# A change to a kernel

A Trainium2 kernel in raw Bass. Each change is traced through the code before it is run; then its result is given, and at the end why.

## The inputs

From the reference program:

~~~python
kernel_name = 'mk_vit_tower_postln_d1_tok_img1024_r4_00a1e9'
~~~

The reference program's inputs, by name, type and shape:

~~~text
x: float32 [8, 3, 256, 256]
L0_tok_scharr: float32 [2, 1, 3, 3]
L0_attn_A_log: float32 [64]
L0_attn_D: float32 [256]
L0_attn_C_re: float32 [256, 64]
L0_attn_C_im: float32 [256, 64]
L0_attn_log_dt: float32 [256]
L0_ffn_Wr1: float32 [256, 64]
L0_ffn_br1: float32 [64]
L0_ffn_Wr2: float32 [64, 8]
L0_ffn_br2: float32 [8]
L0_ffn_Ws1: float32 [256, 1024]
L0_ffn_bs1: float32 [1024]
L0_ffn_Ws2: float32 [1024, 256]
L0_ffn_bs2: float32 [256]
L0_ffn_We1: float32 [8, 256, 1024]
L0_ffn_be1: float32 [8, 1024]
L0_ffn_We2: float32 [8, 1024, 256]
L0_ffn_be2: float32 [8, 256]
~~~

## The kernel

This version passes the check below. Parts that the changes do not touch are left out, as marked.

~~~python
from contextlib import ExitStack
import concourse.bass as bass
import numpy as np
from concourse import mybir
F32 = mybir.dt.float32
F32R = mybir.dt.float32r
I32 = mybir.dt.int32
U32 = mybir.dt.uint32
ALU = mybir.AluOpType
ACT = mybir.ActivationFunctionType
X = mybir.AxisListType.X
P = 128
B, COLORS, L, M = 8, 3, 256, 256
LH = L // P
TILES = B * LH
PAIRS = B // 2
W2 = 2 * M
N_STATE = 64
MP = M // 2
Q = 32
NB = L // Q
GRAY = (0.2989, 0.587, 0.114)
EPS = 1e-5
TOKENS = B * L
E, K_TOP = 8, 2
I, IC = 1024, 8
PAIRS1 = IC // 2
R1 = M // 4
T = 256
SHARED = TOKENS // T
SLOTS = K_TOP * TOKENS // T + E - 1
SLOTS += SLOTS % 2
GR = 8
SMALL = 9 * P + E * E
ZPARTS = 12
SOFT, SOFT2 = 4, 21
def shape_constants():
    pos, freq = np.arange(P)[:, None], np.arange(P)[None, :]
    def waves(n, k):
        ang = np.pi * (n * (2 * k + 1) % (4 * P)) / (2 * P)
        return [np.cos(ang), -np.sin(ang)]
    behind = [w * (pos > 0) for w in waves(pos - P, freq)]
    inverse = [w / P for w in waves(freq, pos)]
    dft = np.stack(waves(pos, freq) + behind + inverse, 1)
    row, col = pos, freq
    bands = [(row - col == dy - 1) for dy in range(3)]
    ramp = np.broadcast_to(col, (P, P))
    seam = np.zeros((P, 2, P))
    seam[0:3, 0, P - 1] = 1
    seam[3:6, 1, 0] = 1
    upto = np.broadcast_to((np.arange(E)[None, :] <= np.arange(E)[:, None]).reshape(1, -1), (P, E * E))
    small = np.concatenate([np.stack(bands + [row == col, row < col, np.ones((P, P)), ramp], 1).reshape(P, -1),
                            seam.reshape(P, -1), upto], 1)
    return np.ascontiguousarray(dft.reshape(P, -1), np.float32), np.ascontiguousarray(small, np.float32)
def front(nc, A, keep):
    hln, xT, scratch = keep["hln"], keep["xT"], keep["scratch"]
    small, eps_t, bank, wr1, br1 = keep["small"], keep["eps"], keep["bank"], keep["wr1"], keep["br1"]
    BAND = [small[:, i * P:(i + 1) * P] for i in range(3)]
    IDENT = small[:, 3 * P:4 * P]
    RAMP = small[:, 6 * P:7 * P]
    SEAM = [small[0:6, (7 + i) * P:(8 + i) * P] for i in range(2)]
    with ExitStack() as ctx:
        def sb(name, shape, dt=F32):
            return ctx.enter_context(nc.sbuf_tensor(name, shape, dt))
        def sem(name):
            return ctx.enter_context(nc.semaphore(name))
        NX = 3
# ... lines 68 to 82 left out
        far = sb("far", [P, MP, NB])
        c_in = sb("c_in", [P, 2, N_STATE])
        d_row = sb("d_row", [1, M])
        zero = sb("zero", [P, SLOTS * T * M // P // ZPARTS])
        taps_k = sb("taps_k", [P, LH, M])
        kf = sb("kf", [P, 2, 3, M])
        prod = sb("prod", [P, 3, 2, 2, W2])
        spec = sb("spec", [P, 3, 2, W2])
        stats = sb("stats", [P, TILES, 6])
        mv = sb("mv", [P, TILES, 2])
        sd = sb("sd", [P, TILES])
        rstd = sb("rstd", [P, TILES])
# ... lines 95 to 104 left out
        s_rows = [sem(f"s_rows{i}") for i in range(PAIRS)]
# ... lines 106 to 114 left out
        s_y = sem("s_y")
        s_stat, s_mv, s_sd, s_rstd = sem("s_stat"), sem("s_mv"), sem("s_sd"), sem("s_rstd")
        s_ln = sem("s_ln")
        s_xt, s_xtc = sem("s_xt"), sem("s_xtc")
        s_r1 = sem("s_r1")
        s_early = keep["s_early"]
        EDGE = [bank[0], bank[1]]
        YB = [bank[2], bank[3]]
        KFB = YB
        SPECTRA = keep["psum"][:, 4:8, :]
        KSUM = [bank[4 + i] for i in range(4)]
# ... lines 126 to 162 left out
        def _(pool):
            pool.memset(gray[:, :, :, 0:1], 0.0).then_inc(s_pad, 1)
            pool.memset(gray[:, :, :, M + 1:M + 2], 0.0).then_inc(s_pad, 1)
            pool.memset(c_decay, 0.0).then_inc(s_cz, 1)
            pool.memset(eps_t[:], EPS).then_inc(s_pad, 1)
            pool.memset(zero[:], 0.0).then_inc(s_pad, 1)
            def sum_filters(n):
                g, lh = n // 2, n % 2
                pool.wait_ge(s_abs, 2 * n + 2)
                pool.tensor_tensor(h[:, lh, g, :], half_abs[:, lh, 0, :], half_abs[:, lh, 1, :],
                                   ALU.add).then_inc(s_h, 1)
            def sum_products(g):
                for k in range(3):
                    pool.wait_ge(s_prod, 6 * g + 2 * k + 2)
                    if g and k == 0:
                        pool.wait_ge(s_y, LH * g)
                    pool.tensor_tensor(spec[:, k, 0, :], prod[:, k, 0, 0, :], prod[:, k, 0, 1, :],
                                       ALU.subtract).then_inc(s_diff, 1)
                    pool.tensor_tensor(spec[:, k, 1, :], prod[:, k, 1, 0, :], prod[:, k, 1, 1, :],
                                       ALU.add).then_inc(s_diff, 1)
                pool.wait_ge(s_diff, 6 * g + 6)
                pool.tensor_tensor(spec[:, 2], spec[:, 1], spec[:, 2], ALU.add).then_inc(s_spec, 1)
            sum_filters(0)
            sum_filters(1)
            sum_filters(2)
            sum_filters(3)
            for g in range(PAIRS):
                sum_products(g)
                if g + 2 < PAIRS:
                    sum_filters(2 * g + 4)
                    sum_filters(2 * g + 5)
# ... lines 194 to 212 left out
            def gray_first(b):
                act.wait_ge(s_image[b % NX], 16 * (b // NX + 1))
                act.activation(gray[:, :, b, 1:M + 1], image[:, b % NX, 0], ACT.Copy,
                               scale=GRAY[0]).then_inc(s_gray1, 1)
# ... lines 217 to 326 left out
            def transposes(g):
                pe.wait_ge(s_ln, g + 1)
                for c in range(2):
                    for t in range(4):
                        mm = pe.transpose(YB[c][:, t * P:(t + 1) * P], hln[:, 4 * g + t, c * P:(c + 1) * P], IDENT)
                    mm.then_inc(s_xt, 1)
# ... lines 333 to 477 left out
def experts(nc, A, keep, out):
    hln, xT, small, eps_t, bank = (keep[k] for k in ("hln", "xT", "small", "eps", "bank"))
# ... lines 480 to 482 left out
    BEFORE, ONES, RAMP = small[:, 4 * P:5 * P], small[:, 5 * P:6 * P], small[:, 6 * P:7 * P]
    IDENT = small[:, 3 * P:4 * P]
    UPTO = small[:, 9 * P:9 * P + E * E].rearrange("p (e f) -> p e f", f=E)
    with ExitStack() as ctx:
        def sb(name, shape, dt=F32):
            return ctx.enter_context(nc.sbuf_tensor(name, shape, dt))
        def sem(name):
            return ctx.enter_context(nc.semaphore(name))
# ... lines 491 to 493 left out
        w2_hi, w2_lo = sb("w2_hi", [P, 2, IC, M], F32R), sb("w2_lo", [P, 2, IC, M], F32R)
        x_hi, x_lo = sb("x_hi", [P, 2, 2, T], F32R), sb("x_lo", [P, 2, 2, T], F32R)
        h1 = keep["scratch"][:].rearrange("p (a t) -> p a t", t=T)
        rows = keep["scratch"][:].rearrange("p (n m) -> p n m", m=M)
        h1_hi, h1_lo = sb("h1_hi", [P, 2, IC, T], F32R), sb("h1_lo", [P, 2, IC, T], F32R)
        xs = sb("xs", [P, 2, 2, M])
        acc = sb("acc", [P, TILES, M])
        y = sb("y", [P, 2, 2, M])
        def rt(name, shape=(P, TILES, E), dt=F32):
            return sb(name, list(shape), dt)
        logit, eq, key, rank = rt("logit"), rt("eq"), rt("key"), rt("rank")
        pick = [rt("pick0"), rt("pick1")]
        best = [rt("best0", (P, TILES)), rt("best1", (P, TILES))]
        both = rt("both")
        col, col2 = rt("col", (P, TILES)), rt("col2", (P, TILES))
        gate_w = rt("gate_w", (P, 2, TILES))
# ... lines 510 to 515 left out
        stats, mv = sb("stats2", [P, TILES, 6]), sb("mv2", [P, TILES, 2])
        sd, rstd = sb("sd2", [P, TILES]), sb("rstd2", [P, TILES])
        s_logit = sem("s_logit")
        s_b1t, s_b1c = sem("s_b1t"), sem("s_b1c")
        s_soft = sem("s_soft")
        s_ro = sem("s_ro")
        s_picked = sem("s_picked")
        s_rank = sem("s_rank")
        s_pos = sem("s_pos")
        s_acc0 = sem("s_acc0")
        s_scat = sem("s_scat")
        s_w1h, s_w1l, s_w2h, s_w2l = sem("s_w1h"), sem("s_w1l"), sem("s_w2h"), sem("s_w2l")
        s_xs = [sem("s_xs0"), sem("s_xs1")]
        s_xt, s_xh, s_xl = sem("s_xt2"), sem("s_xh"), sem("s_xl")
        s_bias = sem("s_bias")
        s_g1, s_silu, s_hhi, s_hlo, s_g2 = sem("s_g1"), sem("s_silu"), sem("s_hhi"), sem("s_hlo"), sem("s_g2")
        s_y = sem("s_y2")
        s_store = [sem("s_store0"), sem("s_store1")]
        s_rows = [sem(f"s_rows2_{i}") for i in range(GR)]
        s_mix, s_used = sem("s_mix"), sem("s_used")
        s_st, s_mv, s_sd, s_rstd, s_fin = sem("s_st2"), sem("s_mv2"), sem("s_sd2"), sem("s_rstd2"), sem("s_fin")
        s_out = sem("s_out")
        G2 = [bank[4], bank[5]]
        XB, RB = bank[6], bank[7]
        xs_d, ys_d = A["xs_d"], A["ys_d"]
        block = ctx.enter_context(nc.Block())
        @block.sync
        def _(sp):
            def load_w1(v, e):
                sp.wait_ge(s_w1l, v)
                sp.dma_start(raw1[:], A["W1"][e].rearrange("(c p) i -> p c i", p=P)).then_inc(s_raw1, 16)
            def load_w2(v, e):
                sp.wait_ge(s_w2l, v)
                sp.dma_start(raw2[:], A["W2"][e].rearrange("(a p) c -> p a c", p=P)).then_inc(s_raw2, 16)
            def load_x(s, par, first=False):
                if not first:
                    sp.wait_ge(s_xt, s - 1)
                sp.dma_start(xs[:, par], xs_d[bass.ds(s * T, T), :].rearrange("(j p) c -> p j c", p=P)
                             ).then_inc(s_xs[par], 16)
            def store_y(s, par):
                sp.wait_ge(s_y, SHARED + s + 1)
                sp.dma_start(ys_d[bass.ds(s * T, T), :].rearrange("(j p) c -> p j c", p=P), y[:, par]
                             ).then_inc(s_store[par], 16)
            def expert_of(s):
                return sp.value_load(slot_e[0:1, bass.ds(s, 1)], min_val=0, max_val=E - 1)
            def slot(s, par, static=True):
                if not static or s + 1 < SLOTS:
                    load_w1(s + 2, expert_of(s + 1))
                    load_x(s + 1, 1 - par, first=static and s == 0)
                load_w2(s + 1, expert_of(s))
                if not static or s >= 2:
                    store_y(s - 2, par)
            sp.wait_ge(s_pos, 1)
            load_w1(1, expert_of(0))
            sp.wait_ge(s_scat, 16 * 2 * TILES)
            load_x(0, 0, first=True)
            slot(0, 0)
            slot(1, 1)
            with sp.Fori(2, SLOTS - 3, 2) as s:
                slot(s, 0, static=False)
                slot(s + 1, 1, static=False)
            for s in range(SLOTS - 2, SLOTS):
                slot(s, s % 2)
            store_y(SLOTS - 2, 0)
            store_y(SLOTS - 1, 1)
            for q in range(4):
                sp.wait_ge(s_fin, q + 1)
                sp.dma_start(out[2 * q:2 * q + 2].rearrange("b (h p) m -> p (b h) m", p=P),
                             acc[:, 4 * q:4 * q + 4, :]).then_inc(s_out, 16)
            sp.wait_ge(s_out, 64)
        @block.gpsimd
        def _(pool):
            for t in range(0, TILES, 4):
                pool.tensor_tensor(acc[:, t:t + 4, :], hln[:, t:t + 4, :],
                                   b2_rows[:, E:E + 1, :].broadcast_to([P, 4, M]), ALU.add).then_inc(s_acc0, 1)
            pool.wait_ge(s_pos, 1)
            for t in range(TILES):
                for k in range(2):
                    pool.indirect_dma_start(xs_d, bass.IndirectOffsetOnAxis(ap=pos[:, k, t:t + 1].bitcast(U32), axis=0),
                                            hln[:, t, :], None).then_inc(s_scat, 16)
            def lo(u, par):
                for j in range(PAIRS1):
                    pool.wait_ge(s_hhi, PAIRS1 * u + j + 1)
                    pool.tensor_tensor(h1_lo[:, par, 2 * j:2 * j + 2, :], h1[:, 2 * j:2 * j + 2, :],
                                       h1_hi[:, par, 2 * j:2 * j + 2, :].bitcast(F32), ALU.subtract).then_inc(s_hlo, 1)
            with pool.Fori(SHARED, SHARED + SLOTS - 1, 2) as u:
                lo(u, 0)
                lo(u + 1, 1)
            for par in range(2):
                pool.wait_ge(s_store[par], 16 * (SLOTS // 2))
            for n in range(2 * TILES):
                if n >= GR:
                    pool.wait_ge(s_mix, n - GR + 1)
                pool.indirect_dma_start(rows[:, n % GR, :], None, ys_d,
                                        bass.IndirectOffsetOnAxis(ap=pos[:, n % 2, n // 2:n // 2 + 1].bitcast(U32), axis=0)
                                        ).then_inc(s_rows[n % GR], 16)
        @block.scalar
        def _(act):
            def w1h(v, par, first=False):
                act.wait_ge(s_raw1, 16 * v + 16)
                if not first:
                    act.wait_ge(s_g1, PAIRS1 * (v + SHARED - 2))
                act.activation(w1_hi[:, par], raw1[:], ACT.Copy).then_inc(s_w1h, 1)
            def w2h(v, par, first=False):
                act.wait_ge(s_raw2, 16 * v + 16)
                if not first:
                    act.wait_ge(s_g2, v + SHARED - 2)
                act.activation(w2_hi[:, par], raw2[:], ACT.Copy).then_inc(s_w2h, 1)
            def xh(u, par, shared, first=False):
                if not first:
                    act.wait_ge(s_g1, PAIRS1 * (u - 1))
                if shared:
                    src = xT[:, :, bass.ds(u * T, T)]
                else:
                    act.wait_ge(s_xt, u - SHARED + 1)
                    src = XB.rearrange("p (c t) -> p c t", c=2)
                act.activation(x_hi[:, par], src, ACT.Copy).then_inc(s_xh, 1)
            def silu(u, par, pairs, bias, shared, first=False):
                for j in pairs:
                    act.wait_ge(s_g1, PAIRS1 * u + j + 1)
                    if not first:
                        act.wait_ge(s_hlo, PAIRS1 * (u - 1) + j + 1)
                    for a in range(2):
                        ic = 2 * j + a
                        ins = act.activation(h1[:, ic, :], bank[j][:, a * T:(a + 1) * T], ACT.Silu,
                                             bias=bias[:, ic:ic + 1])
                    ins.then_inc(s_silu, 1)
                    if shared:
                        act.wait_ge(s_silu, PAIRS1 * u + j + 1)
                        act.activation(h1_hi[:, par, 2 * j:2 * j + 2, :], h1[:, 2 * j:2 * j + 2, :], ACT.Copy
                                       ).then_inc(s_hhi, 1)
            def shared_unit(u, par, first=False):
                b = b1T[:, E * IC:(E + 1) * IC]
                if not first:
                    act.wait_ge(s_g2, u - 1)
                silu(u, par, range(PAIRS1), b, True, first)
            def slot(u, par, last=False):
                s = u - SHARED
                e = act.value_load(slot_e[0:1, bass.ds(s, 1)], min_val=0, max_val=E - 1)
                act.activation(b1_now[:, par, :], b1T[:, bass.ds(e * IC, IC)], ACT.Copy).then_inc(s_bias, 1)
                act.wait_ge(s_bias, s + 1)
                silu(u, par, (0, 1), b1_now[:, par, :], False)
                if not last:
                    w1h(s + 2, par)
                silu(u, par, (2, 3), b1_now[:, par, :], False)
                if not last:
                    xh(u + 1, 1 - par, False)
                w2h(s + 1, 1 - par)
            w1h(0, 0, first=True)
            xh(0, 0, True, first=True)
            xh(1, 1, True, first=True)
            act.wait_ge(s_b1t, 1)
            act.activation(b1T[:], XB[:, 0:(E + 1) * IC], ACT.Copy).then_inc(s_b1c, 1)
            w2h(0, 0, first=True)
            act.wait_ge(s_ro, SOFT)
            act.activation(logit[:], logit[:], ACT.Exp).then_inc(s_soft, 1)
            act.wait_ge(s_ro, SOFT2)
            act.activation(col2[:], col2[:], ACT.Exp, scale=0.5).then_inc(s_soft, 1)
            act.wait_ge(s_pos, 1)
            act.wait_ge(s_b1c, 1)
            shared_unit(0, 0, first=True)
            with act.Fori(1, SHARED - 2, 2) as u:
                shared_unit(u, 1)
                xh(u + 1, 0, True)
                shared_unit(u + 1, 0)
                xh(u + 2, 1, True)
            shared_unit(SHARED - 1, 1)
            w1h(1, 1, first=True)
            xh(SHARED, 0, False)
            with act.Fori(SHARED, SHARED + SLOTS - 3, 2) as u:
                slot(u, 0)
                slot(u + 1, 1)
            slot(SHARED + SLOTS - 2, 0)
            slot(SHARED + SLOTS - 1, 1, last=True)
            for q in range(4):
                act.wait_ge(s_mv, 4 * q + 4)
                act.activation(sd[:, 4 * q:4 * q + 4], mv[:, 4 * q:4 * q + 4, 1], ACT.Sqrt,
                               bias=eps_t[:, 0:1]).then_inc(s_sd, 1)
        @block.tensor
        def _(pe):
            def g1(u, par, wpar, version, first=False):
                pe.wait_ge(s_w1l, version + 1)
                pe.wait_ge(s_xl, u + 1)
                for j in range(PAIRS1):
                    if not first:
                        pe.wait_ge(s_silu, PAIRS1 * (u - 1) + j + 1)
                    for a in range(2):
                        i0 = (2 * j + a) * P
                        parts = [(w, x) for w, x in ((w1_hi, x_hi), (w1_hi, x_lo), (w1_lo, x_hi))]
                        for n, (w, x) in enumerate(parts):
                            for c in range(2):
                                mm = pe.matmul(bank[j][:, a * T:(a + 1) * T], w[:, wpar, c, i0:i0 + P],
                                               x[:, par, c, :], start=(n == 0 and c == 0), stop=(n == 2 and c == 1))
                    mm.then_inc(s_g1, 1)
            def g2(u, par, wpar, version, first=False):
                pe.wait_ge(s_w2l, version + 1)
                if not first:
                    pe.wait_ge(s_y, u - 1)
                pe.wait_ge(s_hlo, PAIRS1 * u + PAIRS1)
                for j in range(2):
                    for ic in range(IC):
                        for n, (h, w) in enumerate(((h1_hi, w2_hi), (h1_hi, w2_lo), (h1_lo, w2_hi))):
                            mm = pe.matmul(G2[par][:, j * M:(j + 1) * M], h[:, par, ic, j * P:(j + 1) * P],
                                           w[:, wpar, ic, :], start=(ic == 0 and n == 0), stop=(ic == IC - 1 and n == 2))
                mm.then_inc(s_g2, 1)
            def transposes(s, par, count, first=False):
                pe.wait_ge(s_xs[par], count)
                if not first:
                    pe.wait_ge(s_xl, SHARED + s)
                for c in range(2):
                    for j in range(2):
                        mm = pe.transpose(XB[:, c * T + j * P:c * T + (j + 1) * P],
                                          xs[:, par, j, c * P:(c + 1) * P], IDENT)
                mm.then_inc(s_xt, 1)
            def slot(s, par, static=True):
                g1(SHARED + s, par, 1 - par, s + 1)
                if not static or s + 1 < SLOTS:
                    transposes(s + 1, 1 - par, 8 * s + (16 if par == 0 else 24))
                if static and s == 0:
                    g2(SHARED - 1, 1, 0, 0)
                else:
                    g2(SHARED + s - 1, 1 - par, par, s)
            pe.transpose(XB[:, 0:(E + 1) * IC], b1_in[:], IDENT[0:(E + 1) * IC, 0:(E + 1) * IC]).then_inc(s_b1t, 1)
            pe.wait_ge(keep["s_relu"], PAIRS)
            for t in range(TILES):
                mm = pe.matmul(RB[:, t * E:(t + 1) * E], r1T[:, t * P:(t + 1) * P], wr2[:], start=True, stop=True)
# ... lines 742 to 751 left out
            g2(0, 0, 0, 0, first=True)
            g1(2, 0, 0, 0)
            g2(1, 1, 0, 0, first=True)
            with pe.Fori(3, SHARED - 2, 2) as u:
                g1(u, 1, 0, 0)
                g2(u - 1, 0, 0, 0)
                g1(u + 1, 0, 0, 0)
                g2(u, 1, 0, 0)
            g1(SHARED - 1, 1, 0, 0)
            transposes(0, 0, 16, first=True)
            g2(SHARED - 2, 0, 0, 0)
            slot(0, 0)
            slot(1, 1)
            with pe.Fori(2, SLOTS - 3, 2) as s:
                slot(s, 0, static=False)
                slot(s + 1, 1, static=False)
            slot(SLOTS - 2, 0)
            slot(SLOTS - 1, 1)
            g2(SHARED + SLOTS - 1, 1, 0, SLOTS)
        @block.vector
        def _(dve):
            done = [0]
            def step(ins):
                done[0] += 1
                ins.then_inc(s_ro, 1)
                dve.wait_ge(s_ro, done[0])
            def w1l(v, par):
                dve.wait_ge(s_w1h, v + 1)
                dve.tensor_tensor(w1_lo[:, par], raw1[:], w1_hi[:, par].bitcast(F32), ALU.subtract).then_inc(s_w1l, 1)
            def w2l(v, par):
                dve.wait_ge(s_w2h, v + 1)
                dve.tensor_tensor(w2_lo[:, par], raw2[:], w2_hi[:, par].bitcast(F32), ALU.subtract).then_inc(s_w2l, 1)
            def xl(u, par, shared):
                dve.wait_ge(s_xh, u + 1)
                src = xT[:, :, bass.ds(u * T, T)] if shared else XB.rearrange("p (c t) -> p c t", c=2)
                dve.tensor_tensor(x_lo[:, par], src, x_hi[:, par].bitcast(F32), ALU.subtract).then_inc(s_xl, 1)
            def h1l(u, par, pairs):
                for j in pairs:
                    dve.wait_ge(s_hhi, PAIRS1 * u + j + 1)
                    dve.tensor_tensor(h1_lo[:, par, 2 * j:2 * j + 2, :], h1[:, 2 * j:2 * j + 2, :],
                                      h1_hi[:, par, 2 * j:2 * j + 2, :].bitcast(F32), ALU.subtract).then_inc(s_hlo, 1)
            def h1h(u, par, pairs):
                dve.wait_ge(s_g2, u - 1)
                for j in pairs:
                    dve.wait_ge(s_silu, PAIRS1 * u + j + 1)
                    dve.tensor_copy(h1_hi[:, par, 2 * j:2 * j + 2, :], h1[:, 2 * j:2 * j + 2, :]).then_inc(s_hhi, 1)
            def y_shared(u, par):
                dve.wait_ge(s_g2, u + 1)
                dve.tensor_tensor(acc[:, bass.ds(2 * u, 2), :], G2[par].rearrange("p (j c) -> p j c", j=2),
                                  acc[:, bass.ds(2 * u, 2), :], ALU.add).then_inc(s_y, 1)
            def y_slot(s, par, first=False):
                dve.wait_ge(s_g2, SHARED + s + 1)
                if not first:
                    dve.wait_ge(s_store[par], 8 * s - 8 * par)
                e = dve.value_load(slot_e[0:1, bass.ds(s, 1)], min_val=0, max_val=E - 1)
                dve.tensor_tensor(y[:, par], G2[par].rearrange("p (j c) -> p j c", j=2),
                                  b2_rows[:, bass.ds(e, 1), :].broadcast_to([P, 2, M]), ALU.add).then_inc(s_y, 1)
            def slot(s, par, static=True):
                if static and s < 2:
                    y_shared(SHARED + s - 2, par)
                else:
                    y_slot(s - 2, par, first=static and s < 4)
                h1h(SHARED + s, par, (0, 1))
                last = static and s == SLOTS - 1
                if not last:
                    w1l(s + 2, par)
                h1h(SHARED + s, par, (2, 3))
                if not last:
                    xl(SHARED + s + 1, 1 - par, False)
                w2l(s + 1, 1 - par)
            def over(ap, n):
                return ap.unsqueeze(2).broadcast_to([P, TILES, n])
            def tiles_of(ap):
                return ap.unsqueeze(1).broadcast_to([P, TILES, E])
            w1l(0, 0)
            xl(0, 0, True)
            xl(1, 1, True)
            dve.wait_ge(s_logit, 1)
            step(dve.tensor_tensor(logit[:], RB[:, 0:128].rearrange("p (t e) -> p t e", e=E), tiles_of(br2[:]), ALU.add))
            step(dve.tensor_scalar(rev[:], RAMP[:, 0:E], -1.0, float(E), ALU.mult, ALU.add))
# ... lines 832 to 846 left out
            step(dve.tensor_tensor(both[:], pick[0][:], pick[1][:], ALU.add))
            step(dve.tensor_reduce(n_exp[:], both[:].rearrange("p t e -> p e t"), X, ALU.add))
            dve.engine_nop().then_inc(s_picked, 1)
            step(dve.tensor_tensor(col2[:], best[1][:], best[0][:], ALU.subtract))
            assert done[0] == SOFT2
            dve.wait_ge(s_soft, 2)
            step(dve.tensor_scalar(col[:], col2[:], 1.0, None, ALU.add))
            step(dve.reciprocal(gate_w[:, 0, :], col[:]))
            step(dve.tensor_tensor(gate_w[:, 1, :], col2[:], gate_w[:, 0, :], ALU.mult))
            dve.wait_ge(s_rank, 1)
            step(dve.tensor_copy(n_exp[:], RB[:, 256:256 + E]))
            step(dve.tensor_scalar(end_e[:], RAMP[:, 0:E], float(T), None, ALU.mult))
# ... lines 859 to 872 left out
            step(dve.tensor_reduce(slot_f[:], cmp[:, 0:SLOTS, :], X, ALU.add))
            step(dve.tensor_scalar(slot_f[:], slot_f[:], float(E - 1), None, ALU.min))
            dve.tensor_copy(slot_e[:], slot_f[:]).then_inc(s_pos, 1)
            dve.wait_ge(s_acc0, 4)
            h1l(0, 0, range(PAIRS1))
            w2l(0, 0)
            h1l(1, 1, range(PAIRS1))
            xl(2, 0, True)
            y_shared(0, 0)
            h1l(2, 0, range(PAIRS1))
            xl(3, 1, True)
            with dve.Fori(3, SHARED - 2, 2) as u:
                y_shared(u - 2, 1)
                h1l(u, 1, range(PAIRS1))
                xl(u + 1, 0, True)
                y_shared(u - 1, 0)
                h1l(u + 1, 0, range(PAIRS1))
                xl(u + 2, 1, True)
            y_shared(SHARED - 3, 1)
            h1l(SHARED - 1, 1, range(PAIRS1))
            w1l(1, 1)
            xl(SHARED, 0, False)
            for s in range(4):
                slot(s, s % 2)
            with dve.Fori(4, SLOTS - 3, 2) as s:
                slot(s, 0, static=False)
                slot(s + 1, 1, static=False)
            for s in range(SLOTS - 2, SLOTS):
                slot(s, s % 2)
            y_slot(SLOTS - 2, 0)
            y_slot(SLOTS - 1, 1)
            for q in range(4):
                for t in range(4 * q, 4 * q + 4):
                    for k in range(2):
                        n = 2 * t + k
                        dve.wait_ge(s_rows[n % GR], 16 * (n // GR + 1))
                        if k:
                            dve.wait_ge(s_mix, n)
                        dve.scalar_tensor_tensor(acc[:, t, :], rows[:, n % GR, :], gate_w[:, k, t:t + 1],
                                                 acc[:, t, :], ALU.mult, ALU.add).then_inc(s_mix, 1)
                for t in range(4 * q, 4 * q + 4):
                    dve.wait_ge(s_mix, 2 * t + 2)
                    dve.bn_stats(stats[:, t, :], acc[:, t, :]).then_inc(s_st, 1)
                for t in range(4 * q, 4 * q + 4):
                    dve.wait_ge(s_st, t + 1)
                    dve.bn_aggr(mv[:, t, :], stats[:, t, :]).then_inc(s_mv, 1)
                dve.wait_ge(s_sd, q + 1)
                dve.reciprocal(rstd[:, 4 * q:4 * q + 4], sd[:, 4 * q:4 * q + 4]).then_inc(s_rstd, 1)
                dve.wait_ge(s_rstd, q + 1)
                for t in range(4 * q, 4 * q + 4):
                    ts = dve.tensor_scalar(acc[:, t, :], acc[:, t, :], mv[:, t, 0:1], rstd[:, t:t + 1],
                                           ALU.subtract, ALU.mult)
                ts.then_inc(s_fin, 1)
def build(nc, A, out):
    with ExitStack() as ctx:
        def sb(name, shape, dt=F32):
            return ctx.enter_context(nc.sbuf_tensor(name, shape, dt))
        keep = {"hln": sb("hln", [P, TILES, M]), "xT": sb("xT", [P, 2, TOKENS]),
                "small": sb("small", [P, SMALL]), "eps": sb("eps", [P, 1]),
                "raw1": sb("raw1", [P, 2, I]), "raw2": sb("raw2", [P, IC, M]),
                "scratch": sb("scratch", [P, TOKENS]), "wr1": sb("wr1", [P, 2, R1]), "br1": sb("br1", [R1, 1]),
                "wr2": sb("wr2", [R1, E]), "br2": sb("br2", [P, E]), "b1_in": sb("b1_in", [(E + 1) * IC, P]),
                "b2_rows": sb("b2_rows", [P, E + 1, M])}
        keep["psum"] = ctx.enter_context(nc.psum_tensor("psum", [P, 8, 512], F32))[:]
        keep["bank"] = [keep["psum"][:, i, :] for i in range(8)]
        for n in ("s_raw1", "s_raw2", "s_zero", "s_early", "s_relu"):
            keep[n] = ctx.enter_context(nc.semaphore(n))
        front(nc, A, keep)
        experts(nc, A, keep, out)
def kernel(**inputs):
# ... lines 943 to 952 left out
    arrays, A = {}, {}
    for n, a in tables.items():
        arrays[f"in_{n}_dram"] = np.ascontiguousarray(a)
        A[n] = nc.dram_tensor(f"in_{n}_dram", a.shape, mybir.dt.from_np(a.dtype), kind="ExternalInput").ap()
    for n in ("xs_d", "ys_d"):
        A[n] = nc.dram_tensor(n, (SLOTS * T, M), F32, kind="Internal").ap()
    out = nc.dram_tensor("out_dram", (B, L, M), F32, kind="ExternalOutput").ap()
    build(nc, A, out)
    r = run_bass_kernel_spmd(nc, [arrays], core_ids=[0])
    return r.results[0]["out_dram"]
~~~

## The check

Each version is built for the chip and then run in the instruction-level simulator with its race detector on. The run must end, and the outputs must be finite and agree with the reference within bounds. A version can fail by a data race, a semaphore race, a deadlock, NaN or inf, wrong values, a read of memory that it has not written, or a refusal by the build. The simulator fills memory that was never written with NaN and refuses most reads of bytes that still belong to an earlier tile.

## Change 1, to the kernel above

~~~diff
--- before.py
+++ after.py
@@ -28,12 +28,16 @@
 R1 = M // 4
 T = 256
 SHARED = TOKENS // T
+FIRST = SHARED // 2
 SLOTS = K_TOP * TOKENS // T + E - 1
-SLOTS += SLOTS % 2
+LAST = FIRST + SLOTS
+UNITS = SHARED + SLOTS
+assert SLOTS % 2 == 1 and FIRST % 2 == 0
 GR = 8
 SMALL = 9 * P + E * E
+XS_ROWS = (SLOTS + 1) * T
 ZPARTS = 12
-SOFT, SOFT2 = 4, 21
+SOFT, GAP = 4, 21
 def shape_constants():
     pos, freq = np.arange(P)[:, None], np.arange(P)[None, :]
     def waves(n, k):
@@ -83,7 +87,7 @@
         far = sb("far", [P, MP, NB])
         c_in = sb("c_in", [P, 2, N_STATE])
         d_row = sb("d_row", [1, M])
-        zero = sb("zero", [P, SLOTS * T * M // P // ZPARTS])
+        zero = sb("zero", [P, XS_ROWS * M // P // ZPARTS])
         taps_k = sb("taps_k", [P, LH, M])
         kf = sb("kf", [P, 2, 3, M])
         prod = sb("prod", [P, 3, 2, 2, W2])
@@ -494,11 +498,11 @@
         w2_hi, w2_lo = sb("w2_hi", [P, 2, IC, M], F32R), sb("w2_lo", [P, 2, IC, M], F32R)
         x_hi, x_lo = sb("x_hi", [P, 2, 2, T], F32R), sb("x_lo", [P, 2, 2, T], F32R)
         h1 = keep["scratch"][:].rearrange("p (a t) -> p a t", t=T)
-        rows = keep["scratch"][:].rearrange("p (n m) -> p n m", m=M)
         h1_hi, h1_lo = sb("h1_hi", [P, 2, IC, T], F32R), sb("h1_lo", [P, 2, IC, T], F32R)
-        xs = sb("xs", [P, 2, 2, M])
+        rows = sb("rows", [P, GR, M])
+        xs = rows[:, 0:4, :].rearrange("p (a j) m -> p a j m", a=2)
+        y = rows[:, 4:8, :].rearrange("p (a j) m -> p a j m", a=2)
         acc = sb("acc", [P, TILES, M])
-        y = sb("y", [P, 2, 2, M])
         def rt(name, shape=(P, TILES, E), dt=F32):
             return sb(name, list(shape), dt)
         logit, eq, key, rank = rt("logit"), rt("eq"), rt("key"), rt("rank")
@@ -538,6 +542,7 @@
         G2 = [bank[4], bank[5]]
         XB, RB = bank[6], bank[7]
         xs_d, ys_d = A["xs_d"], A["ys_d"]
+        BATCHES = ((0, 8), (8, 12), (12, 14), (14, 16))
         block = ctx.enter_context(nc.Block())
         @block.sync
         def _(sp):
@@ -553,13 +558,15 @@
                 sp.dma_start(xs[:, par], xs_d[bass.ds(s * T, T), :].rearrange("(j p) c -> p j c", p=P)
                              ).then_inc(s_xs[par], 16)
             def store_y(s, par):
-                sp.wait_ge(s_y, SHARED + s + 1)
+                sp.wait_ge(s_y, FIRST + s + 1)
                 sp.dma_start(ys_d[bass.ds(s * T, T), :].rearrange("(j p) c -> p j c", p=P), y[:, par]
                              ).then_inc(s_store[par], 16)
             def expert_of(s):
                 return sp.value_load(slot_e[0:1, bass.ds(s, 1)], min_val=0, max_val=E - 1)
             def slot(s, par, static=True):
-                if not static or s + 1 < SLOTS:
+                if static and s + 1 == SLOTS:
+                    load_w1(s + 2, E)
+                else:
                     load_w1(s + 2, expert_of(s + 1))
                     load_x(s + 1, 1 - par, first=static and s == 0)
                 load_w2(s + 1, expert_of(s))
@@ -567,22 +574,22 @@
                     store_y(s - 2, par)
             sp.wait_ge(s_pos, 1)
             load_w1(1, expert_of(0))
-            sp.wait_ge(s_scat, 16 * 2 * TILES)
+            sp.wait_ge(s_scat, 16 * K_TOP * TILES)
             load_x(0, 0, first=True)
             slot(0, 0)
             slot(1, 1)
-            with sp.Fori(2, SLOTS - 3, 2) as s:
+            with sp.Fori(2, SLOTS - 2, 2) as s:
                 slot(s, 0, static=False)
                 slot(s + 1, 1, static=False)
-            for s in range(SLOTS - 2, SLOTS):
-                slot(s, s % 2)
-            store_y(SLOTS - 2, 0)
-            store_y(SLOTS - 1, 1)
-            for q in range(4):
-                sp.wait_ge(s_fin, q + 1)
-                sp.dma_start(out[2 * q:2 * q + 2].rearrange("b (h p) m -> p (b h) m", p=P),
-                             acc[:, 4 * q:4 * q + 4, :]).then_inc(s_out, 16)
-            sp.wait_ge(s_out, 64)
+            slot(SLOTS - 1, 0)
+            load_w2(SLOTS + 1, E)
+            store_y(SLOTS - 2, 1)
+            store_y(SLOTS - 1, 0)
+            for n, (t0, t1) in enumerate(BATCHES):
+                sp.wait_ge(s_fin, n + 1)
+                sp.dma_start(out[t0 // 2:t1 // 2].rearrange("b (h p) m -> p (b h) m", p=P), acc[:, t0:t1, :]
+                             ).then_inc(s_out, 16)
+            sp.wait_ge(s_out, 16 * len(BATCHES))
         @block.gpsimd
         def _(pool):
             for t in range(0, TILES, 4):
@@ -598,11 +605,12 @@
                     pool.wait_ge(s_hhi, PAIRS1 * u + j + 1)
                     pool.tensor_tensor(h1_lo[:, par, 2 * j:2 * j + 2, :], h1[:, 2 * j:2 * j + 2, :],
                                        h1_hi[:, par, 2 * j:2 * j + 2, :].bitcast(F32), ALU.subtract).then_inc(s_hlo, 1)
-            with pool.Fori(SHARED, SHARED + SLOTS - 1, 2) as u:
+            with pool.Fori(FIRST, LAST - 1, 2) as u:
                 lo(u, 0)
                 lo(u + 1, 1)
+            lo(LAST - 1, 0)
             for par in range(2):
-                pool.wait_ge(s_store[par], 16 * (SLOTS // 2))
+                pool.wait_ge(s_store[par], 16 * ((SLOTS + 1 - par) // 2))
             for n in range(2 * TILES):
                 if n >= GR:
                     pool.wait_ge(s_mix, n - GR + 1)
@@ -614,21 +622,21 @@
             def w1h(v, par, first=False):
                 act.wait_ge(s_raw1, 16 * v + 16)
                 if not first:
-                    act.wait_ge(s_g1, PAIRS1 * (v + SHARED - 2))
+                    act.wait_ge(s_g1, PAIRS1 * (v + FIRST - 2))
                 act.activation(w1_hi[:, par], raw1[:], ACT.Copy).then_inc(s_w1h, 1)
             def w2h(v, par, first=False):
                 act.wait_ge(s_raw2, 16 * v + 16)
                 if not first:
-                    act.wait_ge(s_g2, v + SHARED - 2)
+                    act.wait_ge(s_g2, v + FIRST - 2)
                 act.activation(w2_hi[:, par], raw2[:], ACT.Copy).then_inc(s_w2h, 1)
-            def xh(u, par, shared, first=False):
+            def xh(u, par, group=None, first=False):
                 if not first:
                     act.wait_ge(s_g1, PAIRS1 * (u - 1))
-                if shared:
-                    src = xT[:, :, bass.ds(u * T, T)]
+                if group is None:
+                    act.wait_ge(s_xt, u - FIRST + 1)
+                    src = XB.rearrange("p (c t) -> p c t", c=2)
                 else:
-                    act.wait_ge(s_xt, u - SHARED + 1)
-                    src = XB.rearrange("p (c t) -> p c t", c=2)
+                    src = xT[:, :, group * T:(group + 1) * T]
                 act.activation(x_hi[:, par], src, ACT.Copy).then_inc(s_xh, 1)
             def silu(u, par, pairs, bias, shared, first=False):
                 for j in pairs:
@@ -649,48 +657,51 @@
                 if not first:
                     act.wait_ge(s_g2, u - 1)
                 silu(u, par, range(PAIRS1), b, True, first)
-            def slot(u, par, last=False):
-                s = u - SHARED
+            def slot(s, par, last=False):
+                u = FIRST + s
                 e = act.value_load(slot_e[0:1, bass.ds(s, 1)], min_val=0, max_val=E - 1)
                 act.activation(b1_now[:, par, :], b1T[:, bass.ds(e * IC, IC)], ACT.Copy).then_inc(s_bias, 1)
                 act.wait_ge(s_bias, s + 1)
                 silu(u, par, (0, 1), b1_now[:, par, :], False)
-                if not last:
-                    w1h(s + 2, par)
+                w1h(s + 2, par)
                 silu(u, par, (2, 3), b1_now[:, par, :], False)
-                if not last:
-                    xh(u + 1, 1 - par, False)
+                xh(u + 1, 1 - par, FIRST if last else None)
                 w2h(s + 1, 1 - par)
             w1h(0, 0, first=True)
-            xh(0, 0, True, first=True)
-            xh(1, 1, True, first=True)
+            xh(0, 0, 0, first=True)
+            xh(1, 1, 1, first=True)
             act.wait_ge(s_b1t, 1)
             act.activation(b1T[:], XB[:, 0:(E + 1) * IC], ACT.Copy).then_inc(s_b1c, 1)
             w2h(0, 0, first=True)
             act.wait_ge(s_ro, SOFT)
             act.activation(logit[:], logit[:], ACT.Exp).then_inc(s_soft, 1)
-            act.wait_ge(s_ro, SOFT2)
-            act.activation(col2[:], col2[:], ACT.Exp, scale=0.5).then_inc(s_soft, 1)
-            act.wait_ge(s_pos, 1)
             act.wait_ge(s_b1c, 1)
             shared_unit(0, 0, first=True)
-            with act.Fori(1, SHARED - 2, 2) as u:
-                shared_unit(u, 1)
-                xh(u + 1, 0, True)
-                shared_unit(u + 1, 0)
-                xh(u + 2, 1, True)
-            shared_unit(SHARED - 1, 1)
+            act.wait_ge(s_ro, GAP)
+            act.activation(col2[:], col2[:], ACT.Tanh, scale=0.25).then_inc(s_soft, 1)
+            xh(2, 0, 2)
+            shared_unit(1, 1)
+            xh(3, 1, 3)
+            shared_unit(2, 0)
             w1h(1, 1, first=True)
-            xh(SHARED, 0, False)
-            with act.Fori(SHARED, SHARED + SLOTS - 3, 2) as u:
-                slot(u, 0)
-                slot(u + 1, 1)
-            slot(SHARED + SLOTS - 2, 0)
-            slot(SHARED + SLOTS - 1, 1, last=True)
-            for q in range(4):
-                act.wait_ge(s_mv, 4 * q + 4)
-                act.activation(sd[:, 4 * q:4 * q + 4], mv[:, 4 * q:4 * q + 4, 1], ACT.Sqrt,
-                               bias=eps_t[:, 0:1]).then_inc(s_sd, 1)
+            act.wait_ge(s_pos, 1)
+            shared_unit(3, 1)
+            xh(FIRST, 0)
+            slot(0, 0)
+            slot(1, 1)
+            with act.Fori(2, SLOTS - 2, 2) as s:
+                slot(s, 0)
+                slot(s + 1, 1)
+            slot(SLOTS - 1, 0, last=True)
+            for u in range(LAST, UNITS):
+                shared_unit(u, u % 2)
+                if u == LAST:
+                    w2h(SLOTS + 1, 0)
+                if u + 1 < UNITS:
+                    xh(u + 1, (u + 1) % 2, u + 1 - SLOTS)
+            for t0, t1 in BATCHES:
+                act.wait_ge(s_mv, t1)
+                act.activation(sd[:, t0:t1], mv[:, t0:t1, 1], ACT.Sqrt, bias=eps_t[:, 0:1]).then_inc(s_sd, 1)
         @block.tensor
         def _(pe):
             def g1(u, par, wpar, version, first=False):
@@ -721,20 +732,20 @@
             def transposes(s, par, count, first=False):
                 pe.wait_ge(s_xs[par], count)
                 if not first:
-                    pe.wait_ge(s_xl, SHARED + s)
+                    pe.wait_ge(s_xl, FIRST + s)
                 for c in range(2):
                     for j in range(2):
                         mm = pe.transpose(XB[:, c * T + j * P:c * T + (j + 1) * P],
                                           xs[:, par, j, c * P:(c + 1) * P], IDENT)
                 mm.then_inc(s_xt, 1)
             def slot(s, par, static=True):
-                g1(SHARED + s, par, 1 - par, s + 1)
+                g1(FIRST + s, par, 1 - par, s + 1)
                 if not static or s + 1 < SLOTS:
                     transposes(s + 1, 1 - par, 8 * s + (16 if par == 0 else 24))
                 if static and s == 0:
-                    g2(SHARED - 1, 1, 0, 0)
+                    g2(FIRST - 1, 1, 0, 0)
                 else:
-                    g2(SHARED + s - 1, 1 - par, par, s)
+                    g2(FIRST + s - 1, 1 - par, par, s)
             pe.transpose(XB[:, 0:(E + 1) * IC], b1_in[:], IDENT[0:(E + 1) * IC, 0:(E + 1) * IC]).then_inc(s_b1t, 1)
             pe.wait_ge(keep["s_relu"], PAIRS)
             for t in range(TILES):
@@ -752,22 +763,21 @@
             g2(0, 0, 0, 0, first=True)
             g1(2, 0, 0, 0)
             g2(1, 1, 0, 0, first=True)
-            with pe.Fori(3, SHARED - 2, 2) as u:
-                g1(u, 1, 0, 0)
-                g2(u - 1, 0, 0, 0)
-                g1(u + 1, 0, 0, 0)
-                g2(u, 1, 0, 0)
-            g1(SHARED - 1, 1, 0, 0)
+            g1(3, 1, 0, 0)
             transposes(0, 0, 16, first=True)
-            g2(SHARED - 2, 0, 0, 0)
+            g2(2, 0, 0, 0)
             slot(0, 0)
             slot(1, 1)
-            with pe.Fori(2, SLOTS - 3, 2) as s:
+            with pe.Fori(2, SLOTS - 2, 2) as s:
                 slot(s, 0, static=False)
                 slot(s + 1, 1, static=False)
-            slot(SLOTS - 2, 0)
-            slot(SLOTS - 1, 1)
-            g2(SHARED + SLOTS - 1, 1, 0, SLOTS)
+            slot(SLOTS - 1, 0)
+            g1(LAST, 1, 0, SLOTS + 1)
+            g2(LAST - 1, 0, 1, SLOTS)
+            for u in range(LAST + 1, UNITS):
+                g1(u, u % 2, 0, SLOTS + 1)
+                g2(u - 1, (u - 1) % 2, 0, SLOTS + 1)
+            g2(UNITS - 1, (UNITS - 1) % 2, 0, SLOTS + 1)
         @block.vector
         def _(dve):
             done = [0]
@@ -781,9 +791,9 @@
             def w2l(v, par):
                 dve.wait_ge(s_w2h, v + 1)
                 dve.tensor_tensor(w2_lo[:, par], raw2[:], w2_hi[:, par].bitcast(F32), ALU.subtract).then_inc(s_w2l, 1)
-            def xl(u, par, shared):
+            def xl(u, par, group=None):
                 dve.wait_ge(s_xh, u + 1)
-                src = xT[:, :, bass.ds(u * T, T)] if shared else XB.rearrange("p (c t) -> p c t", c=2)
+                src = XB.rearrange("p (c t) -> p c t", c=2) if group is None else xT[:, :, group * T:(group + 1) * T]
                 dve.tensor_tensor(x_lo[:, par], src, x_hi[:, par].bitcast(F32), ALU.subtract).then_inc(s_xl, 1)
             def h1l(u, par, pairs):
                 for j in pairs:
@@ -795,12 +805,12 @@
                 for j in pairs:
                     dve.wait_ge(s_silu, PAIRS1 * u + j + 1)
                     dve.tensor_copy(h1_hi[:, par, 2 * j:2 * j + 2, :], h1[:, 2 * j:2 * j + 2, :]).then_inc(s_hhi, 1)
-            def y_shared(u, par):
+            def y_shared(u, group):
                 dve.wait_ge(s_g2, u + 1)
-                dve.tensor_tensor(acc[:, bass.ds(2 * u, 2), :], G2[par].rearrange("p (j c) -> p j c", j=2),
-                                  acc[:, bass.ds(2 * u, 2), :], ALU.add).then_inc(s_y, 1)
+                dve.tensor_tensor(acc[:, 2 * group:2 * group + 2, :], G2[u % 2].rearrange("p (j c) -> p j c", j=2),
+                                  acc[:, 2 * group:2 * group + 2, :], ALU.add).then_inc(s_y, 1)
             def y_slot(s, par, first=False):
-                dve.wait_ge(s_g2, SHARED + s + 1)
+                dve.wait_ge(s_g2, FIRST + s + 1)
                 if not first:
                     dve.wait_ge(s_store[par], 8 * s - 8 * par)
                 e = dve.value_load(slot_e[0:1, bass.ds(s, 1)], min_val=0, max_val=E - 1)
@@ -808,24 +818,21 @@
                                   b2_rows[:, bass.ds(e, 1), :].broadcast_to([P, 2, M]), ALU.add).then_inc(s_y, 1)
             def slot(s, par, static=True):
                 if static and s < 2:
-                    y_shared(SHARED + s - 2, par)
+                    y_shared(FIRST + s - 2, FIRST + s - 2)
                 else:
                     y_slot(s - 2, par, first=static and s < 4)
-                h1h(SHARED + s, par, (0, 1))
-                last = static and s == SLOTS - 1
-                if not last:
-                    w1l(s + 2, par)
-                h1h(SHARED + s, par, (2, 3))
-                if not last:
-                    xl(SHARED + s + 1, 1 - par, False)
+                h1h(FIRST + s, par, (0, 1))
+                w1l(s + 2, par)
+                h1h(FIRST + s, par, (2, 3))
+                xl(FIRST + s + 1, 1 - par, FIRST if static and s == SLOTS - 1 else None)
                 w2l(s + 1, 1 - par)
             def over(ap, n):
                 return ap.unsqueeze(2).broadcast_to([P, TILES, n])
             def tiles_of(ap):
                 return ap.unsqueeze(1).broadcast_to([P, TILES, E])
             w1l(0, 0)
-            xl(0, 0, True)
-            xl(1, 1, True)
+            xl(0, 0, 0)
+            xl(1, 1, 1)
             dve.wait_ge(s_logit, 1)
             step(dve.tensor_tensor(logit[:], RB[:, 0:128].rearrange("p (t e) -> p t e", e=E), tiles_of(br2[:]), ALU.add))
             step(dve.tensor_scalar(rev[:], RAMP[:, 0:E], -1.0, float(E), ALU.mult, ALU.add))
@@ -847,12 +854,11 @@
             step(dve.tensor_tensor(both[:], pick[0][:], pick[1][:], ALU.add))
             step(dve.tensor_reduce(n_exp[:], both[:].rearrange("p t e -> p e t"), X, ALU.add))
             dve.engine_nop().then_inc(s_picked, 1)
-            step(dve.tensor_tensor(col2[:], best[1][:], best[0][:], ALU.subtract))
-            assert done[0] == SOFT2
-            dve.wait_ge(s_soft, 2)
-            step(dve.tensor_scalar(col[:], col2[:], 1.0, None, ALU.add))
-            step(dve.reciprocal(gate_w[:, 0, :], col[:]))
-            step(dve.tensor_tensor(gate_w[:, 1, :], col2[:], gate_w[:, 0, :], ALU.mult))
+            step(dve.tensor_tensor(col2[:], best[0][:], best[1][:], ALU.subtract))
+            assert done[0] == GAP
+            dve.wait_ge(s_acc0, 4)
+            h1l(0, 0, range(PAIRS1))
+            w2l(0, 0)
             dve.wait_ge(s_rank, 1)
             step(dve.tensor_copy(n_exp[:], RB[:, 256:256 + E]))
             step(dve.tensor_scalar(end_e[:], RAMP[:, 0:E], float(T), None, ALU.mult))
@@ -873,56 +879,84 @@
             step(dve.tensor_reduce(slot_f[:], cmp[:, 0:SLOTS, :], X, ALU.add))
             step(dve.tensor_scalar(slot_f[:], slot_f[:], float(E - 1), None, ALU.min))
             dve.tensor_copy(slot_e[:], slot_f[:]).then_inc(s_pos, 1)
-            dve.wait_ge(s_acc0, 4)
-            h1l(0, 0, range(PAIRS1))
-            w2l(0, 0)
+            dve.wait_ge(s_soft, 2)
+            for k in range(2):
+                step(dve.tensor_scalar(gate_w[:, k, :], col2[:], 0.5 - k, 0.5, ALU.mult, ALU.add))
             h1l(1, 1, range(PAIRS1))
-            xl(2, 0, True)
+            xl(2, 0, 2)
             y_shared(0, 0)
             h1l(2, 0, range(PAIRS1))
-            xl(3, 1, True)
-            with dve.Fori(3, SHARED - 2, 2) as u:
-                y_shared(u - 2, 1)
-                h1l(u, 1, range(PAIRS1))
-                xl(u + 1, 0, True)
-                y_shared(u - 1, 0)
-                h1l(u + 1, 0, range(PAIRS1))
-                xl(u + 2, 1, True)
-            y_shared(SHARED - 3, 1)
-            h1l(SHARED - 1, 1, range(PAIRS1))
+            xl(3, 1, 3)
             w1l(1, 1)
-            xl(SHARED, 0, False)
+            y_shared(1, 1)
+            h1l(3, 1, range(PAIRS1))
+            xl(FIRST, 0)
             for s in range(4):
                 slot(s, s % 2)
-            with dve.Fori(4, SLOTS - 3, 2) as s:
+            with dve.Fori(4, SLOTS - 2, 2) as s:
                 slot(s, 0, static=False)
                 slot(s + 1, 1, static=False)
-            for s in range(SLOTS - 2, SLOTS):
-                slot(s, s % 2)
-            y_slot(SLOTS - 2, 0)
-            y_slot(SLOTS - 1, 1)
-            for q in range(4):
-                for t in range(4 * q, 4 * q + 4):
-                    for k in range(2):
-                        n = 2 * t + k
-                        dve.wait_ge(s_rows[n % GR], 16 * (n // GR + 1))
-                        if k:
-                            dve.wait_ge(s_mix, n)
-                        dve.scalar_tensor_tensor(acc[:, t, :], rows[:, n % GR, :], gate_w[:, k, t:t + 1],
-                                                 acc[:, t, :], ALU.mult, ALU.add).then_inc(s_mix, 1)
-                for t in range(4 * q, 4 * q + 4):
-                    dve.wait_ge(s_mix, 2 * t + 2)
+            slot(SLOTS - 1, 0)
+            def mix(t):
+                for k in range(K_TOP):
+                    n = K_TOP * t + k
+                    dve.wait_ge(s_rows[n % GR], 16 * (n // GR + 1))
+                    if k:
+                        dve.wait_ge(s_mix, n)
+                    dve.scalar_tensor_tensor(acc[:, t, :], rows[:, n % GR, :], gate_w[:, k, t:t + 1],
+                                             acc[:, t, :], ALU.mult, ALU.add).then_inc(s_mix, 1)
+            def moments(t0, t1):
+                for t in range(t0, t1):
                     dve.bn_stats(stats[:, t, :], acc[:, t, :]).then_inc(s_st, 1)
-                for t in range(4 * q, 4 * q + 4):
+                for t in range(t0, t1):
                     dve.wait_ge(s_st, t + 1)
                     dve.bn_aggr(mv[:, t, :], stats[:, t, :]).then_inc(s_mv, 1)
-                dve.wait_ge(s_sd, q + 1)
-                dve.reciprocal(rstd[:, 4 * q:4 * q + 4], sd[:, 4 * q:4 * q + 4]).then_inc(s_rstd, 1)
-                dve.wait_ge(s_rstd, q + 1)
-                for t in range(4 * q, 4 * q + 4):
+            def normalise(n):
+                t0, t1 = BATCHES[n]
+                dve.wait_ge(s_sd, n + 1)
+                dve.reciprocal(rstd[:, t0:t1], sd[:, t0:t1]).then_inc(s_rstd, 1)
+                dve.wait_ge(s_rstd, n + 1)
+                for t in range(t0, t1):
                     ts = dve.tensor_scalar(acc[:, t, :], acc[:, t, :], mv[:, t, 0:1], rstd[:, t:t + 1],
                                            ALU.subtract, ALU.mult)
                 ts.then_inc(s_fin, 1)
+            h = SHARED // 2
+            y_slot(SLOTS - 2, 1)
+            h1l(LAST, LAST % 2, range(PAIRS1))
+            w2l(SLOTS + 1, 0)
+            xl(LAST + 1, 0, h + 1)
+            y_slot(SLOTS - 1, 0)
+            h1l(LAST + 1, 0, range(PAIRS1))
+            xl(LAST + 2, 1, h + 2)
+            y_shared(LAST, h)
+            for t in range(0, 4):
+                mix(t)
+            h1l(LAST + 2, 1, range(PAIRS1))
+            xl(LAST + 3, 0, h + 3)
+            y_shared(LAST + 1, h + 1)
+            for t in range(4, 8):
+                mix(t)
+            h1l(LAST + 3, 0, range(PAIRS1))
+            dve.wait_ge(s_mix, K_TOP * 8)
+            moments(0, 8)
+            dve.wait_ge(s_y, LAST + 2)
+            for t in range(8, 12):
+                mix(t)
+            dve.wait_ge(s_mix, K_TOP * 12)
+            moments(8, 12)
+            normalise(0)
+            y_shared(LAST + 2, h + 2)
+            dve.wait_ge(s_y, LAST + 3)
+            for t in range(12, 16):
+                mix(t)
+            dve.wait_ge(s_mix, K_TOP * 16)
+            normalise(1)
+            moments(12, 14)
+            normalise(2)
+            y_shared(LAST + 3, h + 3)
+            dve.wait_ge(s_y, LAST + 4)
+            moments(14, 16)
+            normalise(3)
 def build(nc, A, out):
     with ExitStack() as ctx:
         def sb(name, shape, dt=F32):
@@ -955,7 +989,7 @@
         arrays[f"in_{n}_dram"] = np.ascontiguousarray(a)
         A[n] = nc.dram_tensor(f"in_{n}_dram", a.shape, mybir.dt.from_np(a.dtype), kind="ExternalInput").ap()
     for n in ("xs_d", "ys_d"):
-        A[n] = nc.dram_tensor(n, (SLOTS * T, M), F32, kind="Internal").ap()
+        A[n] = nc.dram_tensor(n, (XS_ROWS, M), F32, kind="Internal").ap()
     out = nc.dram_tensor("out_dram", (B, L, M), F32, kind="ExternalOutput").ap()
     build(nc, A, out)
     r = run_bass_kernel_spmd(nc, [arrays], core_ids=[0])
~~~

### Trace

1. Hunks in order, with TOKENS = 2048, T = 256 and SHARED = 8.
 - Constants: FIRST = 4, SLOTS = 23, LAST = 27, UNITS = 31, XS_ROWS = 6144. `SOFT2` becomes `GAP`.
 - `zero` and the two DRAM tensors are sized from XS_ROWS.
 - `rows` is its own buffer; `xs` and `y` become views of its rows 0-3 and 4-7.
 - SP: 23 slots, shared weights reloaded as version 24, output in BATCHES.
 - Pool: `lo` for units 4..26, store counts 12 and 11, then the gathers.
 - Act: shared units 0-3, slots as units 4-26, shared units 27-30; Tanh for the gate.
 - PE: the same unit order, with g2 one unit behind.
 - DVE: `h1l` for units 0-3 and 27-30, `h1h` for 4-26, mixing interleaved with the tail units.

2. Space and shapes. `xs` (4 KiB) plus `y` (4 KiB) is replaced by `rows` (8*256*4 = 8 KiB), so there is no growth. `zero` had 24*256*256/128/12 = 1024 columns, and 6144*256/128/12 is also 1024. The declarations of `slot_e`, `slot_f` and `cmp` and the W1/W2 tables are left out. `b1T` and `b2_rows` already hold E+1 entries, which is consistent with index E, but the table shape is not printed.

3. Weight versions. Do the buffer parities still agree after an odd slot count? Slot s uses version s+1 in half (s+1)%2. Slot 22 calls `w1h(24, 0)`, and PE's `g1(LAST, 1, 0, SLOTS + 1)` reads half 0 after `s_w1l` >= 25. `w1h(24)` waits `s_g1` >= 4*26, which finishes unit 25, the last reader of version 22 in half 0. For W2, `g2(LAST - 1, 0, 1, SLOTS)` reads version 23 in half 1. `w2h(24, 0)` waits `s_g2` >= 26, and unit 25 was half 0's last reader. `load_w2(24)` waits `s_w2l` >= 24, given by `w2l(23)`. These agree.

4. X halves. Unit 27 is odd: `xh(27, 1, FIRST)` with group 4, `xl(27, 1, FIRST)`, `g1(27, par 1)`. Then 28 takes half 0 and group 5, up to 30 with group 7. DVE uses h+1, h+2, h+3 = 5, 6, 7. These match.

5. Aliased `rows`. Can a gather overwrite `xs` or `y` too early? Pool waits `s_store[0]` >= 192 (12 even slots) and `s_store[1]` >= 176 (11 odd slots). Store 22 follows `y_slot(22)`, which follows g2 of unit 26, g1, xl, xh and the last transpose of `xs`. All readers are therefore finished, and `rows` no longer shares bytes with `h1`, which the tail units still write.

6. Start-up deadlock? Act runs `shared_unit(0)` before GAP; it needs g1(0), whose weights and x come from DVE's first `w1l` and `xl`. The PE lines around routing are partly left out. DVE signals `s_picked` before `h1l(0)` and only afterwards waits for `s_rank`, so neither printed wait closes a cycle. Units 1-3: `xl(2)` follows `h1l(1)`; g1(2) permits silu(2); `w1l(1, 1)` follows Act's `w1h` after unit 2; `transposes(0)` follows g1(3); `xl(4)` follows that. Each has a producer ahead of it.

7. Gate. Previously e = exp((b1-b0)/2), with weights 1/(1+e) and e/(1+e). Now t = tanh((b0-b1)/4), with weights 0.5+0.5t and 0.5-0.5t. These are equal: sigmoid(z) = 0.5 + 0.5*tanh(z/2) with z = (b0-b1)/2.

8. Tail progress. `g2(28)` waits `s_y` >= 27, given by `y_slot(22)`; `g2(30)` waits 29, given by `y_shared(28)`. Act waits `s_mv` 8, 12, 14, 16; DVE emits moments 0-8 and 8-12 before `normalise(0)` and `normalise(1)`, then 12-14 and 14-16 before the last two. Mixing tiles 8-11 follows `s_y` >= 29, and `mix(14)`, `mix(15)` precede `y_shared(30)` with `s_mix` >= 32 between. No cycle appears.

9. `s_hlo` has two incrementing engines: DVE for units 0-3, Pool for 4-26, DVE again for 27-30. Are the hand-overs ordered?
 First hand-over: DVE issues `h1l(3)`, then `h1h(4)`. Pool's `lo(4)` waits `s_hhi` >= 17, raised by `h1h(4)` behind `h1l(3)` on the strict-FIFO VectorE queue. Further, `h1h(4)` waits `s_g2` >= 3 and `s_silu` >= 17; silu(4,0) waits `s_hlo` >= 13. Pool's new increments start only behind DVE's old ones.

10. Second hand-over, unit 26 to 27. Pool performs lo(26,0..3), raising `s_hlo` to 105, 106, 107, 108. Act in `shared_unit(27)` waits `s_g2` >= 26, then for pair 0 waits `s_g1` >= 109 and
 `act.wait_ge(s_hlo, PAIRS1 * (u - 1) + j + 1)`, that is 105. It writes `h1` pair 0, then `h1_hi`, raising `s_hhi` to 109. DVE's `h1l(27)` waits `s_hhi` >= 109 and raises `s_hlo`.
 Must lo(26,1) have finished by then? Only lo(26,0) is required by the value 105.

11. Every other route to that order is tested. PE's `g1(27)` precedes `g2(26)` in the program, so the wait `s_hlo` >= 108 inside `g2(26)` comes later. g1(27) itself waits `s_w1l` 25, `s_xl` 28 and silu(26,j), none raised by Pool. `s_g2` >= 26 covers units 0..25, and g2(25) needed only `s_hlo` >= 104. DVE before `h1l(27)` runs `y_slot(21)`, which waits `s_g2` >= 26 and a store. Pool raises no other semaphore in this span. Nothing orders lo(26,1) before h1l(27,0).

12. Consequence: Act's wait for pair 1, `s_hlo` >= 106, can be met by Pool's lo(26,1) or by DVE's h1l(27,0). Met by the latter, silu(27,1) may overwrite `h1` chunks 2-3 while Pool still reads them. Likewise `g2(26)`'s 108 could be filled by DVE increments while `h1_lo` of unit 26 is incomplete. In the before version no DVE `h1l` followed Pool's part, so this hand-over is new. In typical timing Pool finishes early, since g1(27) takes a while, but that is duration, not a semaphore.

13. `s_hhi` goes from DVE back to Act at the same place. Act's hhi(27,0) follows g1(27), which waits `s_xl` >= 28; `xl(27)` stands behind `h1h(26, (2, 3))` on DVE. That hand-over is ordered, unlike `s_hlo`.

14. `pool.Fori(FIRST, LAST - 1, 2)` is (4, 26, 2). With an exclusive end it covers 4..25 and `lo(26)` follows. An inclusive end would repeat 26 and add 27, making the `s_hlo` fault worse; the other loops have odd spans and do not settle the convention.

15. Weighing: data, parity, aliasing and progress all hold on the printed lines. The one fault is `s_hlo` at unit 27, where two unordered engines increment a semaphore with waits in between. A race detector working from ordering should report it on every schedule; the overwrite of `h1` needs an unlucky one. The forecast is a semaphore race.

Verdict before the run: it fails with a semaphore race (chance of passing: 14 in 100).

### Result

The version failed with a semaphore race.

~~~text
SemaphoreRace: DVE (I-3807) increments semaphore 177:s_hlo from 108 to 109 and is not ordered after Activation (I-1803)'s wait for it >= 106, which can be met by Pool (I-1271) (incremented it to 106) and also by this update: on hardware the wait may pass after either.
~~~

## Trying a fix

Steps 10 to 12 found it: Activation's `s_hlo` >= 106 is pair 1 of unit 27, Pool's 106 is lo(26,1), and DVE's 108 to 109 is h1l(27,0). DVE should wait for Pool's increment to 108 first; its single tail entry covers all four pairs.

~~~diff
--- before.py
+++ after.py
@@ -923,4 +923,5 @@
             h = SHARED // 2
             y_slot(SLOTS - 2, 1)
+            dve.wait_ge(s_hlo, PAIRS1 * LAST)
             h1l(LAST, LAST % 2, range(PAIRS1))
             w2l(SLOTS + 1, 0)
~~~

With `PAIRS1 * LAST` = 108, every DVE increment of the tail is ordered after all of Pool's, which closes the Activation waits 105 to 108 and the one in `g2(26)`. Pool reaches 108 from `h1h(26)`, already issued by DVE, so no cycle forms. No space is added. The printed tail counts agree; a second fault in the new mixing or in a left-out line remains the risk, so a pass is likely but not sure. Chance of passing: 85 in 100.

The patched version passed the check.

The run confirms that DVE's wait for 108 before `h1l(LAST, LAST % 2, range(PAIRS1))` closes the race, and it shows no further fault in the tail; the patched version was not run on a chip. The patch cures the fault. It gives up only the overlap of DVE's `h1l` for unit 27 with Pool's unfinished `lo(LAST - 1, 0)`, which was the unordered part, and Act still enters unit 27 on its own waits.

## Why change 1 failed

For a wait for at least a count, an increment that the wait did not count is safe when it is ordered after the wait, or after the increments that the wait counted. DVE's increment in h1l(27,0) was ordered neither after Activation's wait for 106 nor after Pool's increment to 106.

On a chip the code lets Act overwrite `h1` chunks while Pool still reads them, or PE read an unfinished `h1_lo`. Whether Pool ever lags that far is not run.

The kernel before the change has the same waits, but no DVE `h1l` follows Pool's part there.

The trace in hindsight. The trace's forecast was right. Steps 10 and 11 hold and decided it, and step 12 named the wait that the message reports. Step 14's doubt about the end of `pool.Fori(FIRST, LAST - 1, 2)` is not the reported fault, and the patched version passes with that loop unchanged. Steps 2 and 6 leaned on left-out declarations and routing lines; the patched version's pass leaves no fault there that this check catches. The overwrite in step 12 was not run.

To carry over. When a change makes one engine resume incrementing a semaphore after another engine's run of increments, check that each new increment is ordered after every wait that the old run is meant to meet, or after the old increments that such a wait counts. A wait for the old run's last count before the new increments gives the second.
